# A change to a kernel

A Trainium2 kernel in raw Bass. Each change is traced through the code before it is run; then its result is given, and at the end why.

## The inputs

From the reference program:

~~~python
kernel_name = 'mk_gnn_preln_d1_gnn_r8_eb6b12'
_drawn_inputs = setup_inputs
def setup_inputs(seed: int=0):
    np.random.seed(seed)
    _w = jnp.asarray
    def _rec_inputs():
        import jax
        import jax.numpy as jnp
        _gk = jax.random.key(seed)
        x = -0.0003713 + 1 * jax.random.normal(jax.random.fold_in(_gk, 1), (12500, 128), jnp.float32)
        src = jax.random.randint(jax.random.fold_in(_gk, 2), (400000,), 0, 12500, jnp.int32)
        dst = jnp.minimum((12500 * jax.random.uniform(jax.random.fold_in(_gk, 3), (400000,)) ** 2.0).astype(jnp.int32), 99999)
        _o = jnp.argsort(dst, stable=True)
        src = src[_o]
        dst = dst[_o]
        edge_attr_64 = -8.16379e-05 + 0.999858 * jax.random.normal(jax.random.fold_in(_gk, 12), (400000, 64), jnp.float32)
        return (x, src, dst, edge_attr_64)
    x, src, dst, edge_attr_64 = _rec_inputs()
    def _L0_gnn_setup():
        import jax, jax.numpy as jnp
        import numpy as np
        N_NODES = 12500
        N_EDGES = 200000
        NDIM_IN = 128
        EDIMS = 64
        NDIM_OUT = 128
        NUM_HEADS = 4
        HEAD_DIM = NDIM_OUT // NUM_HEADS
        key = jax.random.key(seed)
        ks = jax.random.split(key, 10)
        in_dim = NDIM_IN + EDIMS
        b1 = float(np.sqrt(6.0 / (in_dim + NDIM_OUT)))
        b2 = float(np.sqrt(6.0 / (NDIM_OUT + NDIM_OUT)))
        bav = float(np.sqrt(6.0 / (NUM_HEADS + HEAD_DIM)))
        return {'nfeats': jax.random.normal(ks[0], (N_NODES, NDIM_IN), dtype=jnp.float32), 'efeats': jax.random.normal(ks[1], (N_EDGES, EDIMS), dtype=jnp.float32), 'src': jax.random.randint(ks[2], (N_EDGES,), 0, N_NODES, dtype=jnp.int32), 'dst': jax.random.randint(ks[3], (N_EDGES,), 0, N_NODES, dtype=jnp.int32), 'W_proj_w': jax.random.uniform(ks[4], (NDIM_OUT, in_dim), jnp.float32, -b1, b1), 'W_proj_b': jnp.zeros((NDIM_OUT,), jnp.float32), 'attn_vec': jax.random.uniform(ks[5], (NUM_HEADS, HEAD_DIM), jnp.float32, -bav, bav), 'W_out_w': jax.random.uniform(ks[6], (NDIM_OUT, NDIM_OUT), jnp.float32, -b2, b2), 'W_out_b': jnp.zeros((NDIM_OUT,), jnp.float32), 'ln_gamma': jnp.ones((NDIM_OUT,), jnp.float32), 'ln_beta': jnp.zeros((NDIM_OUT,), jnp.float32)}
    _L0_gnn_all = _L0_gnn_setup()
    _L0_gnn_in = {k: v for k, v in _L0_gnn_all.items() if k in ('W_proj_w', 'W_proj_b', 'attn_vec', 'W_out_w', 'W_out_b', 'ln_gamma', 'ln_beta')}
    del _L0_gnn_all
    return {'x': x, 'src': src, 'dst': dst, 'edge_attr_64': edge_attr_64, 'L0_gnn_W_proj_w': _L0_gnn_in['W_proj_w'], 'L0_gnn_W_proj_b': _L0_gnn_in['W_proj_b'], 'L0_gnn_attn_vec': _L0_gnn_in['attn_vec'], 'L0_gnn_W_out_w': _L0_gnn_in['W_out_w'], 'L0_gnn_W_out_b': _L0_gnn_in['W_out_b'], 'L0_gnn_ln_gamma': _L0_gnn_in['ln_gamma'], 'L0_gnn_ln_beta': _L0_gnn_in['ln_beta']}
def setup_inputs(seed=0):
    import zlib
    import numpy as np
    out = dict(_drawn_inputs(seed))
    spreads = {'L0_gnn_W_proj_b': (0.0, 0.1),
     'L0_gnn_W_out_b': (0.0, 0.1),
     'L0_gnn_ln_gamma': (1.0, 0.2),
     'L0_gnn_ln_beta': (0.0, 0.1)}
    factors = {}
    for name, (base, spread) in spreads.items():
        noise = np.random.default_rng([zlib.crc32(name.encode()), seed]).standard_normal(out[name].shape)
        drawn = base * np.exp(spread * noise) if base else spread * noise
        out[name] = jnp.asarray(drawn.astype(out[name].dtype))
    for name, factor in factors.items():
        out[name] = (out[name] * factor).astype(out[name].dtype)
    return out
~~~

## The kernel

This version passes the check below. Parts that the changes do not touch are left out, as marked.

~~~python
from contextlib import ExitStack
import concourse.bass as bass
from concourse import mybir
P = 128
HEADS = 4
D = 128
ED = 64
HD = D // HEADS
TW = D + HEADS
UW = TW + 1
TILES = 25
GH = HEADS * TILES
SE = TILES * P
CT = 3
CHUNKS = -(-TILES // CT)
LAG = 6
BIG = 1.0e30
EPS = 1e-5
UNROLL = 4
GRP = 4
ALU = mybir.AluOpType
ACT = mybir.ActivationFunctionType
F32 = mybir.dt.float32
# ... lines 24 to 38 stand in the diff
    LEFT = range(2 + TURNS * UNROLL, NS)
    with ExitStack() as ctx:
        def sb(name, shape, dt=F32):
# ... lines 42 to 49 stand in the diff
        agg_ps = ps[2:5]
        lt_ps, pw_ps, sm_ps = ps[5], ps[6], ps[7]
        UC = max((BLK + 1) * UW, NC * TW)
        U = sb("U", [P, UC])
        h = sb("h", [P, NC * D])
        WK = max(2 * TILES * UW + 2 * SE, 4 * SE + 1, NC * D)
        work = sb("work", [P, WK])
        G = [work[:, q * TILES * UW:(q + 1) * TILES * UW].rearrange("p (t w) -> p t w", w=UW) for q in range(2)]
        ef_sb = [work[0:ED, 2 * TILES * UW + q * SE:2 * TILES * UW + (q + 1) * SE] for q in range(2)]
        ncrel_all = sb("ncrel_all", [P, TILES, NS])
# ... lines 60 to 80 left out
        hot = sb("hot", [1, P])
        dr = sb("dr", [1, HEADS])
        dr2 = sb("dr2", [1, HEADS])
# ... lines 84 to 91 stand in the diff
        wx = sb("wx", [P, TW])
        we = sb("we", [ED, TW])
        wnat = sb("wnat", [P, D + ED])
        ablk = sb("ablk", [P, HEADS])
        bcol = sb("bcol", [P, 1])
        bwide = sb("bwide", [P, P])
        ones = sb("ones", [P, P])
        bias = sb("bias", [P, TW])
        wo = sb("wo", [P, D])
# ... lines 101 to 114 stand in the diff
        boffs = sb("boffs", [P, TILES], I32)
        base = sb("base", [P, TILES])
        ids_flat = ncrel_all[:].rearrange("p t s -> p (t s)")
        LB = BLK * HEADS
# ... lines 119 to 121 left out
        rowf = ids_flat[:, 2 * LB + BLK:2 * LB + 2 * BLK] if TILES * NS >= 10 * BLK else sb("rowf", [P, BLK])
        rowi = sb("rowi", [P, BLK], I32)
        s_w = sem("s_w")
        s_blk = sem("s_blk")
# ... lines 126 to 142 stand in the diff
        s_z = sem("s_z")
        s_u0 = sem("s_u0")
# ... lines 145 to 170 left out
        s_agg = sem("s_agg")
        s_acc = sem("s_acc")
# ... lines 173 to 232 stand in the diff
                    sp.wait_ge(s_add, (s - 1) * CHUNKS)
                    settle(sp)
# ... lines 235 to 243 left out
                if peel and s == 0:
                    sp.wait_ge(s_boff, 16)
                settle(sp)
                sp.dma_start(boff[q][:], boff_dram[bass.ds(s, 1), :]).then_inc(s_off[q], 16)
                if not peel or s >= 2:
                    sp.wait_ge(s_r, (s - 1) * 5)
                    settle(sp)
# ... lines 251 to 259 stand in the diff
            for s in LEFT:
# ... lines 261 to 279 stand in the diff
            pool.wait_ge(s_const, 1)
            pool.affine_select(out=ident[:], in_=ones[:], compare_op=ALU.is_equal, fill=0.0, base=0,
                               pattern=[[-1, P]], channel_multiplier=1).then_inc(s_const, 1)
            pool.affine_select(out=tri[:], in_=ones[:], compare_op=ALU.is_gt, fill=0.0, base=0,
# ... lines 284 to 290 stand in the diff
                    if not isinstance(s, int) or s >= 2:
                        pool.wait_ge(s_agg, (s - 2) * TILES + chunk_tiles(c)[-1] + 1)
# ... lines 293 to 299 left out
            with nc.Fori(0, TURNS, engines=(pool.engine,), hint_back_edge=True) as k:
                for j in range(UNROLL):
                    gathers(k * UNROLL + 2 + j, j % 2, k * (UNROLL // 2) + 1 + j // 2)
            for s in LEFT:
# ... lines 304 to 362 stand in the diff
                peel = isinstance(s, int)
                if c == 0:
# ... lines 365 to 367 left out
                bank = e_ps[(q * CHUNKS + c) % 2]
                for i, t in enumerate(chunk_tiles(c)):
                    mm = pe.matmul(bank[:, i * TW:(i + 1) * TW], ef_sb[q][:, t * P:(t + 1) * P], we[:],
                                   start=True, stop=True)
                mm.then_inc(s_e, 1)
            def attention(u, step):
                if step == 0:
# ... lines 375 to 377 left out
                    pe.transpose(lt_ps[0:GH, 0:P], lc[:], ident[:]).then_inc(s_lt, 1)
                if step == 1:
                    pe.wait_ge(s_sc1, 2 * u + 2)
                    pe.wait_ge(s_cut, 4 * u + 4)
                    for i, col in enumerate((pre[:, P - 1:P], cutmin[:, 0:1], suf[:, 0:1], cutmin[:, 1:2])):
                        mm = pe.transpose(sm_ps[0:1, i * GH:(i + 1) * GH], col, ident[0:GH, 0:GH])
# ... lines 384 to 438 left out
            for s in LEFT:
                period(s, s % 2, s // 2, more=s + 1 < NS)
            period(NS, NS % 2, 0, new=False, more=False)
# ... lines 442 to 531 stand in the diff
            dve.wait_ge(s_u0, 2)
            def add_chunk(s, q, turn, c):
# ... lines 534 to 537 left out
                dve.tensor_tensor(rows, rows,
                                  e_ps[(q * CHUNKS + c) % 2][:, 0:len(ts) * TW].rearrange("p (t w) -> p t w", w=TW),
                                  ALU.add).then_inc(s_add, 1)
            def node_ids(s, q):
# ... lines 542 to 545 left out
                dve.tensor_tensor(started[:], cur, before, ALU.not_equal).then_inc(s_id, 1)
# ... lines 547 to 664 left out
            def period(s, q, turn, offs, new=True, att=True, old=True, cur=True):
                if old and offs is None:
                    offs = offsets(q, turn - 1)
                for c in range(CHUNKS):
# ... lines 669 to 699 left out
                        node_ids(s, q)
                    if new and c == 6:
# ... lines 702 to 707 stand in the diff
                    offs = period(k * UNROLL + 2 + j, j % 2, k * (UNROLL // 2) + 1 + j // 2, offs if j else None)
            for i, s in enumerate(LEFT):
                offs = period(s, s % 2, s // 2, offs if i else None)
# ... lines 711 to 716 stand in the diff
            dve.tensor_scalar(den3, ub[:, :, D:TW], 1.0 / BIG, None, ALU.max).then_inc(s_n, 1)
            dve.tensor_scalar(empty[:], ub[:, :, D], 0.0, float(4 * N), ALU.is_equal, ALU.mult).then_inc(s_n, 1)
            dve.wait_ge(s_n, 2)
            dve.reciprocal(rden[:], den[:]).then_inc(s_n, 1)
            dve.tensor_tensor(rowf[:], empty[:], ub[:, :, UW - 1], ALU.add).then_inc(s_n, 1)
            dve.wait_ge(s_n, 4)
            dve.tensor_copy(rowi[:], rowf[:]).then_inc(s_n, 1)
            dve.wait_ge(s_n, 5)
            for b in range(BLK):
# ... lines 726 to 777 stand in the diff
                    act.wait_ge(s_sel, (s - 1) * CHUNKS)
                    act.wait_ge(s_r, (s - 1) * 5)
                act.copy(ncrel[q][:], ncrel_all[:, :, bass.ds(s, 1)].rearrange("p t o -> p (t o)")).then_inc(s_ncr, 1)
            def select(v, q, cc):
# ... lines 782 to 788 left out
                for i, t in enumerate(ts):
                    act.activation(dist[par][:, i, :], iota[:], ACT.Abs, bias=ncrel[q][:, t:t + 1]).then_inc(s_dist, 1)
# ... lines 791 to 794 left out
                act.activation(sel[cc % 3][:, 0:len(ts), :], dist[par][:, 0:len(ts), :], ACT.Relu,
                               bias=1.0, scale=-1.0).then_inc(s_sel, 1)
# ... lines 797 to 823 left out
            with nc.Fori(0, TURNS, engines=(act.engine,), hint_back_edge=True) as k:
                for j in range(UNROLL):
                    period(k * UNROLL + 2 + j, j % 2)
            for s in LEFT:
# ... lines 828 to 846 stand in the diff
    ns = E // SE
    padded = np.pad(dst, 1, constant_values=-1)
    t = lambda a: a.reshape(ns, TILES, P).transpose(0, 2, 1)
    meta = np.concatenate([t(src), t(dst), t(padded[:E])], axis=2)
    after = lambda n, k: padded[k::n][:E // n, None]
# ... lines 852 to 856 left out
    named = dict(x=x, meta=meta, seg=seg, dq=dq, ef=ef, w_nat=W_proj_w, w_t=W_proj_w.T, b_proj=row(W_proj_b),
                 attn=attn_vec, wo_t=W_out_w.T, b_out=row(W_out_b), gamma=row(ln_gamma), beta=row(ln_beta))
    return {f"in_{k}": np.ascontiguousarray(v) for k, v in named.items()}
def kernel(**inputs):
# ... lines 861 to 863 left out
    ins = {k.replace("L0_gnn_", ""): np.asarray(v) for k, v in inputs.items()}
# ... lines 865 to 870 left out
~~~

## The check

Each version is built for the chip and then run in the instruction-level simulator with its race detector on. The run must end, and the outputs must be finite and agree with the reference within bounds. A version can fail by a data race, a semaphore race, a deadlock, NaN or inf, wrong values, a read of memory that it has not written, or a refusal by the build. The simulator fills memory that was never written with NaN and refuses most reads of bytes that still belong to an earlier tile.

## Change 1, to the kernel above

~~~diff
--- before.py
+++ after.py
@@ -24,15 +24,13 @@
 I32 = mybir.dt.int32
 def chunk_tiles(c):
     return range(c * CT, min(c * CT + CT, TILES))
-def node_rows(n):
-    return max(p for p in range(1, P + 1) if n % p == 0)
 def gnn_layer(nc, x, meta, seg, dq, ef, w_nat, w_t, b_proj, attn, wo_t, b_out, gamma, beta, out):
     N = x.shape[0]
     NS = meta.shape[0]
-    NP = node_rows(N)
-    NC = N // NP
-    assert 3 + UNROLL <= NS <= P and NC % GRP == 0
-    NG = NC // GRP
+    NC = -(-N // P)
+    FULL = N // P
+    assert 3 + UNROLL <= NS <= P and NC > GRP
+    NG = -(-NC // GRP)
     BLK = -(-min(N, NS * SE) // P)
     NT = NS * TILES
     TURNS = (NS - 3) // UNROLL
@@ -42,8 +40,8 @@
             return ctx.enter_context(nc.sbuf_tensor(name, shape, dt))
         def sem(name):
             return ctx.enter_context(nc.semaphore(name))
-        table = nc.dram_tensor("table_dram", (N, TW), F32, kind="Internal").ap()
-        neigh = nc.dram_tensor("neigh_dram", (N, D), F32, kind="Internal").ap()
+        table = nc.dram_tensor("table_dram", (NC * P, TW), F32, kind="Internal").ap()
+        neigh = nc.dram_tensor("neigh_dram", (NC * P, D), F32, kind="Internal").ap()
         boff_dram = nc.dram_tensor("boff_dram", (NS, TILES), I32, kind="Internal").ap()
         ps = [ctx.enter_context(nc.psum_tensor(f"ps{i}", [P, 512], F32)) for i in range(8)]
         e_ps = ps[0:2]
@@ -84,8 +82,9 @@
         rr = sb("rr", [1, HEADS])
         r1 = sb("r1", [1, HEADS])
         fac = sb("fac", [P, HEADS])
-        dist = [sb(f"dist{i}", [P, CT, 2 * P]) for i in range(2)]
-        sel = [sb(f"sel{i}", [P, CT, 2 * P]) for i in range(3)]
+        selmem = sb("selmem", [P, 5 * CT * 2 * P])
+        mats = [selmem[:, i * CT * 2 * P:(i + 1) * CT * 2 * P].rearrange("p (t n) -> p t n", n=2 * P) for i in range(5)]
+        dist, sel = mats[0:2], mats[2:5]
         ident = sb("ident", [P, P])
         tri = sb("tri", [P, P])
         iota = sb("iota", [P, 2 * P])
@@ -101,14 +100,15 @@
         bo = sb("bo", [1, D])
         gam = sb("gam", [P, D])
         bet = sb("bet", [P, D])
-        stats = sb("stats", [P, GRP, 6])
+        stats = sb("stats", [P, 2, GRP, 6])
         mv = sb("mv", [P, NC, 2])
         sd = sb("sd", [P, NC])
         rstd = sb("rstd", [P, NC])
         nmr = sb("nmr", [P, NC])
+        eps = sb("eps", [P, 1])
         colT = [sb(f"colT{i}", [P, GRP * P]) for i in range(2)]
-        act_o = [sel[i][:].rearrange("p t n -> p (t n)")[:, 0:GRP * D] for i in range(2)]
-        res = [dist[i][:].rearrange("p t n -> p (t n)")[:, 0:GRP * D] for i in range(2)]
+        act_o = [selmem[:, i * GRP * D:(i + 1) * GRP * D] for i in range(4)]
+        res = [selmem[:, i * GRP * D:(i + 1) * GRP * D] for i in range(4, 7)]
         off = sb("off", [P, 1])
         cst = sb("cst", [P, TILES], I32)
         bint = sb("bint", [P, TILES], I32)
@@ -126,17 +126,22 @@
         s_pass = {e: sem(f"s_pass{i}") for i, e in enumerate(
             (nc.sync.engine, nc.gpsimd.engine, nc.tensor.engine, nc.vector.engine))}
         s_const = sem("s_const")
-        s_x = sem("s_x")
         s_dq = sem("s_dq")
-        s_a = sem("s_a")
+        s_wc = sem("s_wc")
         s_aw = sem("s_aw")
+        s_h0 = sem("s_h0")
+        s_st = sem("s_st")
+        s_sq = sem("s_sq")
+        s_nm = sem("s_nm")
         s_ac = sem("s_ac")
         s_hT = sem("s_hT")
         s_hTc = sem("s_hTc")
         s_hp = sem("s_hp")
         s_tab = sem("s_tab")
         s_tout = sem("s_tout")
+        s_first = sem("s_first")
         s_seg = sem("s_seg")
+        s_rel = sem("s_rel")
         s_segt = sem("s_segt")
         s_segc = sem("s_segc")
         s_boff = sem("s_boff")
@@ -173,60 +178,59 @@
         s_usc = sem("s_usc")
         s_n = sem("s_n")
         s_nb = sem("s_nb")
-        s_sca = sem("s_sca")
-        s_zin = sem("s_zin")
-        s_y = sem("s_y")
+        s_w0 = sem("s_w0")
+        s_xd = sem("s_xd")
+        s_sca = [sem(f"s_sca{i}") for i in range(4)]
+        s_zin = [sem(f"s_zin{i}") for i in range(4)]
         s_yT = sem("s_yT")
         s_yTc = sem("s_yTc")
         s_o = sem("s_o")
         s_re = sem("s_re")
-        s_dv = sem("s_dv")
-        s_sq = sem("s_sq")
+        s_dst = sem("s_dst")
+        s_dsq = sem("s_dsq")
+        s_dnm = sem("s_dnm")
+        s_norm = sem("s_norm")
         s_res = sem("s_res")
-        s_out = [sem(f"s_out{i}") for i in range(2)]
+        s_out = [sem(f"s_out{i}") for i in range(3)]
         block = ctx.enter_context(nc.Block())
-        x_cols = x.rearrange("(p c) d -> p (c d)", c=NC)
-        out_cols = out.rearrange("(p c) d -> p (c d)", c=NC)
-        XL = 5 if NC % 5 == 0 and (NC // 5) % GRP == 0 else 1
-        XC = NC // XL
+        def cols_of(dram, c0, c1):
+            return dram[c0 * P:c1 * P, :].rearrange("(c p) d -> p c d", p=P)
+        def cols_in(sbuf, c0, c1, w=D):
+            return sbuf[:, c0 * w:c1 * w].rearrange("p (c d) -> p c d", d=w)
+        def group(g):
+            return g * GRP, min(GRP, NC - g * GRP)
+        x_cuts = [0] + list(range(GRP, NC - 4 * GRP, 5 * GRP)) + [NC]
+        x_piece = [max(i for i in range(len(x_cuts) - 1) if x_cuts[i] <= g * GRP) for g in range(NG)]
+        s_x = [sem(f"s_x{i}") for i in range(len(x_cuts) - 1)]
+        TP = 5
         WLOADS = 13
         dq_v = work[:, 0:SE + 1].bitcast(I32)
         st_v = work[:, SE + 1:2 * SE + 1]
         c_v = work[:, 2 * SE + 1:3 * SE + 1]
         nc_v = work[:, 3 * SE + 1:4 * SE + 1]
-        BPT = 512 // NS if NS >= 8 else 4
-        BT = min(BPT, 4)
+        BT = min(512 // NS, 4)
         NBT = -(-TILES // BT)
-        SB_STEPS = 9
+        SCAN_SLOT, BASE_SLOT, IDS_SLOT = 2, 5, 8
+        SLOTS = max(NG + 4, IDS_SLOT + NBT + 1)
+        def load_nodes(eng, dst, c0, c1, arrived):
+            if min(c1, FULL) > c0:
+                eng.dma_start(cols_in(dst, c0, min(c1, FULL)), cols_of(x, c0, min(c1, FULL))).then_inc(arrived, 16)
+            if c1 > FULL:
+                eng.dma_start(dst[0:N - FULL * P, FULL * D:NC * D], x[FULL * P:N, :]).then_inc(arrived, 16)
+        def count_nodes(c0, c1):
+            return (min(c1, FULL) > c0) + (c1 > FULL)
+        def scattered(g):
+            return sum(max(0, min(GRP, BLK - GRP * i)) for i in range(g % 4, g + 1, 4))
         def settle(eng):
             eng.sem_inc(s_pass[eng.engine], 1)
         @block.sync
         def _(sp):
-            for c in range(XL):
-                sp.dma_start(h[0:NP, c * XC * D:(c + 1) * XC * D],
-                             x_cols[:, c * XC * D:(c + 1) * XC * D]).then_inc(s_x, 16)
-                sp.wait_ge(s_x, 16 * (c + 1))
-                if c == 0:
-                    sp.dma_start(wnat[:], w_nat).then_inc(s_w, 16)
-                    sp.dma_start(wx[:, 0:D], w_t[0:D, :]).then_inc(s_w, 16)
-                    sp.dma_start(we[:, 0:D], w_t[D:D + ED, :]).then_inc(s_w, 16)
-                    sp.wait_ge(s_blk, 1)
-                    for i in range(HEADS):
-                        sp.dma_start(ablk[i * HD:(i + 1) * HD, i:i + 1],
-                                     attn[i:i + 1, :].rearrange("a d -> d a")).then_inc(s_w, 16)
-                    sp.dma_start(bcol[:], b_proj.rearrange("a d -> d a")).then_inc(s_w, 16)
-                    sp.dma_start(bias[:, 0:D], b_proj.to_broadcast([P, D])).then_inc(s_w, 16)
-                    sp.dma_start(wo[:], wo_t).then_inc(s_w, 16)
-                    sp.dma_start(bo[:], b_out).then_inc(s_w, 16)
-                    sp.dma_start(gam[:], gamma.to_broadcast([P, D])).then_inc(s_w, 16)
-                    sp.dma_start(bet[:], beta.to_broadcast([P, D])).then_inc(s_w, 16)
+            for i in range(len(x_cuts) - 1):
+                if x_cuts[i + 1] == NC:
+                    sp.wait_ge(s_h0, 1)
+                load_nodes(sp, h, x_cuts[i], x_cuts[i + 1], s_x[i])
+                if i == 0:
                     sp.dma_start(dq_v[0:NS, :], dq).then_inc(s_dq, 16)
-            sp.wait_ge(s_seg, 8)
-            sp.dma_start(boff_dram, boffs[0:NS, :]).then_inc(s_boff, 16)
-            sp.wait_ge(s_tab, NG)
-            sp.dma_start(table.rearrange("(p c) w -> p (c w)", c=NC), U[0:NP, 0:NC * TW]).then_inc(s_tout, 16)
-            sp.wait_ge(s_u0, 1)
-            sp.dma_start(neigh.rearrange("(p c) d -> p (c d)", c=NC), U[0:NP, 0:NC * D]).then_inc(s_z, 16)
             def loads(s, q):
                 peel = isinstance(s, int)
                 if not peel or s >= 2:
@@ -251,9 +255,17 @@
                     sp.wait_ge(s_cut, (s - 1) * 4)
                 settle(sp)
                 sp.dma_start(seg_sb[q][:], seg[bass.ds(s, 1)].rearrange("o r e -> (o r) e")).then_inc(s_seg_in[q], 16)
+            sp.wait_ge(s_seg, 6)
+            sp.dma_start(boff_dram, boffs[0:NS, :]).then_inc(s_boff, 16)
+            for g in range(0, NG, TP):
+                sp.wait_ge(s_tab, min(g + TP, NG))
+                c0, c1 = g * GRP, min((g + TP) * GRP, NC)
+                sp.dma_start(cols_of(table, c0, c1), cols_in(U, c0, c1, TW)).then_inc(s_tout, 16)
             sp.wait_ge(s_segt, 1 + NBT)
             loads(0, 0)
             loads(1, 1)
+            sp.wait_ge(s_u0, 1)
+            sp.dma_start(cols_of(neigh, 0, NC), cols_in(U, 0, NC)).then_inc(s_z, 16)
             with nc.Fori(0, TURNS, engines=(sp.engine,), hint_back_edge=True) as k:
                 for j in range(UNROLL):
                     loads(k * UNROLL + 2 + j, j % 2)
@@ -261,19 +273,29 @@
                 loads(s, s % 2)
             sp.wait_ge(s_agg, NT)
             sp.wait_ge(s_add, NS * CHUNKS)
-            sp.dma_start(work[0:NP, 0:NC * D], x_cols).then_inc(s_x, 16)
-            sp.wait_ge(s_sca, 16 * BLK)
-            for c in range(XL):
-                sp.dma_start(U[0:NP, c * XC * D:(c + 1) * XC * D],
-                             neigh.rearrange("(p c) d -> p (c d)", c=NC)[:, c * XC * D:(c + 1) * XC * D]
-                             ).then_inc(s_zin, 16)
-                sp.wait_ge(s_zin, 16 * (c + 1))
-            for g in range(NG):
-                sp.wait_ge(s_res, 3 * (g + 1))
-                sp.dma_start(out_cols[:, g * GRP * D:(g + 1) * GRP * D],
-                             res[g % 2][0:NP, :]).then_inc(s_out[g % 2], 16)
-            for i in range(2):
-                sp.wait_ge(s_out[i], 16 * ((NG + 1 - i) // 2))
+            load_nodes(sp, work, 0, FULL, s_xd)
+            if NC > FULL:
+                sp.wait_ge(s_w0, 1)
+                load_nodes(sp, work, FULL, NC, s_xd)
+            STORE_LAG = 6
+            for g in range(NG + STORE_LAG):
+                if g < NG:
+                    if g * GRP < BLK:
+                        sp.wait_ge(s_sca[g % 4], 16 * scattered(g))
+                    c0, k = group(g)
+                    sp.dma_start(cols_in(U, c0, c0 + k), cols_of(neigh, c0, c0 + k)).then_inc(s_zin[g % 4], 16)
+                if g >= STORE_LAG:
+                    j = g - STORE_LAG
+                    c0, k = group(j)
+                    sp.wait_ge(s_res, 3 * (j + 1))
+                    full = min(k, FULL - c0)
+                    if full > 0:
+                        sp.dma_start(cols_of(out, c0, c0 + full), cols_in(res[j % 3], 0, full)).then_inc(s_out[j % 3], 16)
+                    if full < k:
+                        sp.dma_start(out[FULL * P:N, :],
+                                     res[j % 3][0:N - FULL * P, full * D:k * D]).then_inc(s_out[j % 3], 16)
+            for i in range(3):
+                sp.wait_ge(s_out[i], 16 * sum(count_nodes(group(j)[0], sum(group(j))) for j in range(i, NG, 3)))
         @block.gpsimd
         def _(pool):
             pool.memset(ones[:], 1.0).then_inc(s_const, 1)
@@ -284,7 +306,12 @@
                                pattern=[[1, P]], channel_multiplier=-1).then_inc(s_const, 1)
             pool.iota(iota[:], pattern=[[1, 2 * P]], base=0, channel_multiplier=0,
                       allow_small_or_imprecise_dtypes=True).then_inc(s_const, 1)
-            pool.wait_ge(s_tout, 16)
+            pool.wait_ge(s_seg, 7)
+            pool.tensor_tensor(nc_v[0:NS, :].rearrange("p (t e) -> p t e", e=P),
+                               base[0:NS, :].unsqueeze(2).to_broadcast([NS, TILES, P]),
+                               c_v[0:NS, :].rearrange("p (t e) -> p t e", e=P), ALU.subtract).then_inc(s_rel, 1)
+            pool.wait_ge(s_segt, 1 + NBT)
+            pool.wait_ge(s_tout, 16 * -(-NG // TP))
             def gathers(s, q, turn):
                 pool.wait_ge(s_meta[q], (turn + 1) * 16)
                 for c in range(CHUNKS):
@@ -304,59 +331,60 @@
                 gathers(s, s % 2, s // 2)
             pool.wait_ge(s_z, 16)
             for b in range(BLK):
+                g = b // GRP
+                if b % GRP == 0 and g >= 4:
+                    pool.wait_ge(s_sca[g % 4], 16 * scattered(g - 4))
                 pool.wait_ge(s_nb, b + 1)
                 pool.indirect_dma_start(neigh, bass.IndirectOffsetOnAxis(ap=rowi[:, b:b + 1], axis=0),
                                         U[:, b * UW:b * UW + D], None,
-                                        bounds_check=N - 1, oob_is_err=False).then_inc(s_sca, 16)
-            for c in range(XL):
-                pool.wait_ge(s_zin, 16 * (c + 1))
-                for g in range(c * XC // GRP, (c + 1) * XC // GRP):
-                    a, e = g * GRP * D, (g + 1) * GRP * D
-                    pool.tensor_tensor(h[0:NP, a:e], h[0:NP, a:e], U[0:NP, a:e], ALU.add).then_inc(s_y, 1)
+                                        bounds_check=N - 1, oob_is_err=False).then_inc(s_sca[g % 4], 16)
         @block.tensor
         def _(pe):
             pe.wait_ge(s_const, 4)
             pe.wait_ge(s_w, 16 * WLOADS)
             pe.matmul(ps[7][:, 0:HEADS], wnat[:, 0:D], ablk[:], start=True, stop=True)
             pe.matmul(ps[7][0:ED, 4:4 + HEADS], wnat[:, D:D + ED], ablk[:], start=True, stop=True)
-            pe.wait_ge(s_a, 2)
+            pe.wait_ge(s_wc, 2)
             pe.matmul(ps[7][:, 8:8 + HEADS], bwide[:], ablk[:], start=True, stop=True).then_inc(s_aw, 1)
-            def turn_group(g, src, ready, value, done, free, freed):
-                pe.wait_ge(ready, value)
+            def transposes(g):
+                c0, k = group(g)
+                pe.wait_ge(s_ac, g + 1)
                 if g >= 2:
-                    pe.wait_ge(free, freed)
-                for i in range(GRP):
-                    j = (g * GRP + i) * D
-                    mm = pe.transpose(ps[g % 2][:, i * NP:(i + 1) * NP], src[0:NP, j:j + D], ident[0:NP, 0:NP])
-                mm.then_inc(done, 1)
-            def rows_group(g):
+                    pe.wait_ge(s_hTc, g - 1)
+                for i in range(k):
+                    mm = pe.transpose(ps[g % 2][:, i * P:(i + 1) * P], h[:, (c0 + i) * D:(c0 + i + 1) * D], ident[:])
+                mm.then_inc(s_hT, 1)
+            def table_rows(g):
                 pe.wait_ge(s_hTc, g + 1)
                 if g == 0:
-                    pe.wait_ge(s_a, 5)
+                    pe.wait_ge(s_wc, 5)
                 if g >= 2:
                     pe.wait_ge(s_tab, g - 1)
-                for i in range(GRP):
+                for i in range(group(g)[1]):
                     bank = ps[2 + 2 * (g % 2) + i // 2]
-                    mm = pe.matmul(bank[0:NP, (i % 2) * TW:(i % 2) * TW + TW],
-                                   colT[g % 2][:, i * NP:(i + 1) * NP], wx[:], start=True, stop=True)
+                    mm = pe.matmul(bank[:, (i % 2) * TW:(i % 2) * TW + TW],
+                                   colT[g % 2][:, i * P:(i + 1) * P], wx[:], start=True, stop=True)
                 mm.then_inc(s_hp, 1)
-            for g in range(NG + 1):
-                if g < NG:
-                    turn_group(g, h, s_ac, g + 1, s_hT, s_hTc, g - 1)
-                if g >= 1:
-                    rows_group(g - 1)
-            pe.wait_ge(s_seg, 2)
-            pe.matmul(ps[6][0:NS, 0:1], tri[0:NS, 0:NS], c_v[0:NS, SE - 1:SE], start=True, stop=True).then_inc(s_segt, 1)
-            pe.wait_ge(s_seg, SB_STEPS)
-            for b in range(NBT):
-                if b >= 2:
-                    pe.wait_ge(s_segc, b - 1)
-                if b < 2:
-                    pe.wait_ge(s_hTc, NG)
-                for i, t in enumerate(range(b * BT, min(b * BT + BT, TILES))):
-                    mm = pe.transpose(ps[b % 2][:, i * NS:(i + 1) * NS], nc_v[0:NS, t * P:(t + 1) * P],
-                                      ident[0:NS, 0:NS])
-                mm.then_inc(s_segt, 1)
+            for sl in range(SLOTS):
+                if sl < NG:
+                    transposes(sl)
+                if 1 <= sl <= NG:
+                    table_rows(sl - 1)
+                if sl == SCAN_SLOT + 1:
+                    pe.wait_ge(s_seg, 1)
+                    pe.wait_ge(s_wc, 5)
+                    pe.matmul(ps[6][0:NS, 0:1], tri[0:NS, 0:NS], c_v[0:NS, SE - 1:SE], start=True,
+                              stop=True).then_inc(s_segt, 1)
+                b = sl - IDS_SLOT
+                if 0 <= b < NBT:
+                    if b == 0:
+                        pe.wait_ge(s_rel, 1)
+                    if b >= 2:
+                        pe.wait_ge(s_segc, b - 1)
+                    for i, t in enumerate(range(b * BT, min(b * BT + BT, TILES))):
+                        mm = pe.transpose(ps[6 + b % 2][:, i * NS:(i + 1) * NS], nc_v[0:NS, t * P:(t + 1) * P],
+                                          ident[0:NS, 0:NS])
+                    mm.then_inc(s_segt, 1)
             pe.wait_ge(s_segc, NBT)
             pe.wait_ge(s_tab, NG)
             def edge_part(s, q, turn, c):
@@ -442,90 +470,111 @@
             period(NS + 1, (NS + 1) % 2, 0, new=False, att=False, cur=False, more=False)
             for g in range(NG + 1):
                 if g < NG:
-                    turn_group(g, h, s_y, g + 1, s_yT, s_yTc, g - 1)
+                    c0, k = group(g)
+                    pe.wait_ge(s_zin[g % 4], 16 * (g // 4 + 1))
+                    if g >= 2:
+                        pe.wait_ge(s_yTc, g - 1)
+                    for i in range(k):
+                        yT, cols = ps[g % 2][:, i * P:(i + 1) * P], slice((c0 + i) * D, (c0 + i + 1) * D)
+                        pe.matmul(yT, h[:, cols], ident[:], start=True, stop=False)
+                        mm = pe.matmul(yT, U[:, cols], ident[:], start=False, stop=True)
+                    mm.then_inc(s_yT, 1)
                 if g >= 1:
                     j = g - 1
                     pe.wait_ge(s_yTc, j + 1)
                     if j >= 2:
                         pe.wait_ge(s_re, j - 1)
-                    for i in range(GRP):
-                        o = ps[2 + j % 2][0:NP, i * D:(i + 1) * D]
-                        pe.matmul(o, ones[0:1, 0:NP], bo[0:1, :], start=True, stop=False)
-                        mm = pe.matmul(o, colT[j % 2][:, i * NP:(i + 1) * NP], wo[:], start=False, stop=True)
+                    for i in range(group(j)[1]):
+                        o = ps[2 + j % 2][:, i * D:(i + 1) * D]
+                        pe.matmul(o, ones[0:1, :], bo[0:1, :], start=True, stop=False)
+                        mm = pe.matmul(o, colT[j % 2][:, i * P:(i + 1) * P], wo[:], start=False, stop=True)
                     mm.then_inc(s_o, 1)
         @block.vector
         def _(dve):
             dve.memset(ablk[:], 0.0).then_inc(s_blk, 1)
-            dve.wait_ge(s_w, 16 * WLOADS)
-            dve.wait_ge(s_const, 4)
-            dve.memset(rowi[:], 0).then_inc(s_a, 1)
-            dve.tensor_scalar(bwide[:], ones[:], bcol[:, 0:1], None, ALU.mult).then_inc(s_a, 1)
-            dve.wait_ge(s_aw, 1)
-            dve.tensor_copy(wx[:, D:TW], ps[7][:, 0:HEADS]).then_inc(s_a, 1)
-            dve.tensor_copy(we[:, D:TW], ps[7][0:ED, 4:4 + HEADS]).then_inc(s_a, 1)
-            dve.tensor_copy(bias[:, D:TW], ps[7][:, 8:8 + HEADS]).then_inc(s_a, 1)
-            dve.wait_ge(s_a, 5)
-            def moments(g, src, cols, chain, n0):
-                n = n0
-                for i in range(GRP):
-                    dve.bn_stats(stats[0:NP, i, :], src(i)).then_inc(chain, 1)
-                n += GRP
-                dve.wait_ge(chain, n)
-                for i in range(GRP):
-                    dve.bn_aggr(mv[0:NP, cols + i, :], stats[0:NP, i, :]).then_inc(chain, 1)
-                n += GRP
-                dve.wait_ge(chain, n)
-                dve.tensor_scalar(sd[0:NP, cols:cols + GRP], mv[0:NP, cols:cols + GRP, 1], EPS, None,
-                                  ALU.add).then_inc(chain, 1)
-                return n + 1
-            def inverse(cols, sq, value, chain, n):
-                dve.wait_ge(sq, value)
-                dve.reciprocal(rstd[0:NP, cols:cols + GRP], sd[0:NP, cols:cols + GRP]).then_inc(chain, 1)
-                dve.wait_ge(chain, n + 1)
-                dve.scalar_tensor_tensor(out=nmr[0:NP, cols:cols + GRP], in0=mv[0:NP, cols:cols + GRP, 0],
-                                         scalar=-1.0, in1=rstd[0:NP, cols:cols + GRP],
-                                         op0=ALU.mult, op1=ALU.mult).then_inc(chain, 1)
-                return n + 2
+            dve.memset(eps[:], EPS)
+            dve.memset(h[:, (NC - 1) * D:NC * D], 0.0).then_inc(s_h0, 1)
+            def weight_columns(step):
+                if step == 0:
+                    dve.wait_ge(s_w, 16 * WLOADS)
+                    dve.wait_ge(s_const, 4)
+                    dve.memset(rowi[:], 0).then_inc(s_wc, 1)
+                    dve.tensor_scalar(bwide[:], ones[:], bcol[:, 0:1], None, ALU.mult).then_inc(s_wc, 1)
+                if step == 1:
+                    dve.wait_ge(s_aw, 1)
+                    dve.tensor_copy(wx[:, D:TW], ps[7][:, 0:HEADS]).then_inc(s_wc, 1)
+                    dve.tensor_copy(we[:, D:TW], ps[7][0:ED, 4:4 + HEADS]).then_inc(s_wc, 1)
+                    dve.tensor_copy(bias[:, D:TW], ps[7][:, 8:8 + HEADS]).then_inc(s_wc, 1)
+                    dve.wait_ge(s_wc, 5)
+            def bn_stats(g, src, done):
+                for i in range(group(g)[1]):
+                    ins = dve.bn_stats(stats[:, g % 2, i, :], src[:, i * D:(i + 1) * D])
+                ins.then_inc(done, 1)
+            def bn_aggr(g, done):
+                c0, k = group(g)
+                dve.wait_ge(done, 2 * g + 1)
+                for i in range(k):
+                    ins = dve.bn_aggr(mv[:, c0 + i, :], stats[:, g % 2, i, :])
+                ins.then_inc(done, 1)
+            def inverse(g, sqrt_done, done):
+                c0, k = group(g)
+                dve.wait_ge(sqrt_done, g + 1)
+                dve.reciprocal(rstd[:, c0:c0 + k], sd[:, c0:c0 + k]).then_inc(done, 1)
+            def minus_mean(g, done):
+                c0, k = group(g)
+                dve.wait_ge(done, 2 * g + 1)
+                dve.scalar_tensor_tensor(out=nmr[:, c0:c0 + k], in0=mv[:, c0:c0 + k, 0], scalar=-1.0,
+                                         in1=rstd[:, c0:c0 + k], op0=ALU.mult, op1=ALU.mult).then_inc(done, 1)
             def store_rows(g):
                 dve.wait_ge(s_hp, g + 1)
-                for half in range(2):
-                    bank = ps[2 + 2 * (g % 2) + half]
-                    c0 = (g * GRP + 2 * half) * TW
+                c0, k = group(g)
+                for i in range(0, k, 2):
+                    n = min(2, k - i)
                     ins = dve.tensor_tensor(
-                        U[0:NP, c0:c0 + 2 * TW].rearrange("p (t w) -> p t w", w=TW),
-                        bank[0:NP, 0:2 * TW].rearrange("p (t w) -> p t w", w=TW),
-                        bias[0:NP, :].unsqueeze(1).to_broadcast([NP, 2, TW]), ALU.add)
+                        cols_in(U, c0 + i, c0 + i + n, TW),
+                        ps[2 + 2 * (g % 2) + i // 2][:, 0:n * TW].rearrange("p (t w) -> p t w", w=TW),
+                        bias[:].unsqueeze(1).to_broadcast([P, n, TW]), ALU.add)
                 ins.then_inc(s_tab, 1)
-            n = 5
-            for g in range(NG):
-                c0 = g * GRP
-                dve.wait_ge(s_x, 16 * (c0 // XC + 1))
-                n = moments(g, lambda i: h[0:NP, (c0 + i) * D:(c0 + i + 1) * D], c0, s_a, n)
-                n = inverse(c0, s_sq, g + 1, s_a, n)
-                if g >= 1:
-                    store_rows(g - 1)
-            store_rows(NG - 1)
-            STEPS_A = n
-            dve.wait_ge(s_dq, 16)
-            dve.tensor_tensor(st_v[0:NS, :], dq_v[0:NS, 1:SE + 1], dq_v[0:NS, 0:SE], ALU.not_equal).then_inc(s_seg, 1)
-            dve.wait_ge(s_seg, 1)
-            dve.tensor_tensor_scan(c_v[0:NS, :], st_v[0:NS, :], st_v[0:NS, :], 0.0, ALU.add, ALU.max).then_inc(s_seg, 1)
-            dve.wait_ge(s_segt, 1)
-            dve.tensor_copy(off[0:NS, :], ps[6][0:NS, 0:1]).then_inc(s_seg, 1)
-            dve.wait_ge(s_seg, 3)
-            dve.tensor_scalar(c_v[0:NS, :], c_v[0:NS, :], off[0:NS, 0:1], -1.0, ALU.add, ALU.add).then_inc(s_seg, 1)
-            dve.wait_ge(s_seg, 4)
-            dve.tensor_copy(cst[0:NS, :], c_v[0:NS, 0:SE:P]).then_inc(s_seg, 1)
-            dve.wait_ge(s_seg, 5)
-            dve.tensor_scalar(bint[0:NS, :], cst[0:NS, :], 7, None, ALU.logical_shift_right).then_inc(s_seg, 1)
-            dve.wait_ge(s_seg, 6)
-            dve.tensor_scalar(base[0:NS, :], bint[0:NS, :], float(P), None, ALU.mult).then_inc(s_seg, 1)
-            dve.tensor_scalar(boffs[0:NS, :], bint[0:NS, :], float(UW), None, ALU.mult).then_inc(s_seg, 1)
-            dve.wait_ge(s_seg, 8)
-            dve.tensor_tensor(nc_v[0:NS, :].rearrange("p (t e) -> p t e", e=P),
-                              base[0:NS, :].unsqueeze(2).to_broadcast([NS, TILES, P]),
-                              c_v[0:NS, :].rearrange("p (t e) -> p t e", e=P), ALU.subtract).then_inc(s_seg, 1)
-            dve.wait_ge(s_tout, 16)
+            def block_offsets():
+                dve.wait_ge(s_segt, 1)
+                dve.tensor_copy(off[0:NS, :], ps[6][0:NS, 0:1]).then_inc(s_seg, 1)
+                dve.wait_ge(s_seg, 2)
+                dve.tensor_scalar(base[0:NS, :], c_v[0:NS, 0:SE:P], off[0:NS, 0:1], -1.0, ALU.add, ALU.add).then_inc(s_seg, 1)
+                dve.wait_ge(s_seg, 3)
+                dve.tensor_copy(cst[0:NS, :], base[0:NS, :]).then_inc(s_seg, 1)
+                dve.wait_ge(s_seg, 4)
+                dve.tensor_scalar(bint[0:NS, :], cst[0:NS, :], 7, None, ALU.logical_shift_right).then_inc(s_seg, 1)
+                dve.wait_ge(s_seg, 5)
+                dve.tensor_scalar(base[0:NS, :], bint[0:NS, :], float(P), None, ALU.mult)
+                dve.tensor_scalar(boffs[0:NS, :], bint[0:NS, :], float(UW), None, ALU.mult).then_inc(s_seg, 1)
+                dve.wait_ge(s_seg, 6)
+                dve.tensor_scalar(base[0:NS, :], base[0:NS, :], off[0:NS, 0:1], 1.0, ALU.subtract, ALU.add).then_inc(s_seg, 1)
+            for sl in range(SLOTS):
+                if sl < NG:
+                    c0, k = group(sl)
+                    i = x_piece[sl]
+                    dve.wait_ge(s_x[i], 16 * count_nodes(x_cuts[i], x_cuts[i + 1]))
+                    bn_stats(sl, h[:, c0 * D:(c0 + k) * D], s_st)
+                if 1 <= sl <= NG:
+                    inverse(sl - 1, s_sq, s_nm)
+                if sl < NG:
+                    bn_aggr(sl, s_st)
+                if 1 <= sl <= NG:
+                    minus_mean(sl - 1, s_nm)
+                if sl in (0, 1):
+                    weight_columns(sl)
+                if 3 <= sl < NG + 3:
+                    store_rows(sl - 3)
+                if sl == SCAN_SLOT - 1:
+                    dve.wait_ge(s_dq, 16)
+                    dve.tensor_tensor(st_v[0:NS, :], dq_v[0:NS, 1:SE + 1], dq_v[0:NS, 0:SE],
+                                      ALU.not_equal).then_inc(s_first, 1)
+                if sl == SCAN_SLOT:
+                    dve.wait_ge(s_first, 1)
+                    dve.tensor_tensor_scan(c_v[0:NS, :], st_v[0:NS, :], st_v[0:NS, :], 0.0, ALU.add, ALU.max).then_inc(s_seg, 1)
+                if sl == BASE_SLOT:
+                    block_offsets()
+            dve.wait_ge(s_tout, 16 * -(-NG // TP))
             dve.memset(U[:], 0.0).then_inc(s_u0, 1)
             dve.memset(ext[:], -BIG).then_inc(s_u0, 1)
             dve.wait_ge(s_segt, 1 + NBT)
@@ -702,6 +751,7 @@
                         cuts(s, q, turn)
                 return offs
             period(0, 0, 0, None, att=False, old=False, cur=False)
+            dve.wait_ge(s_z, 16)
             period(1, 1, 0, None, old=False)
             with nc.Fori(0, TURNS, engines=(dve.engine,), hint_back_edge=True) as k:
                 for j in range(UNROLL):
@@ -711,6 +761,9 @@
             offs = period(NS, NS % 2, NS // 2, offs, new=False)
             period(NS + 1, (NS + 1) % 2, (NS + 1) // 2, offs, new=False, att=False, cur=False)
             dve.wait_ge(s_acc, NT)
+            dve.wait_ge(s_agg, NT)
+            if NC > FULL:
+                dve.memset(work[:, FULL * D:NC * D], 0.0).then_inc(s_w0, 1)
             ub = U[:, 0:BLK * UW].rearrange("p (b w) -> p b w", w=UW)
             den3 = den[:].rearrange("p (b h) -> p b h", h=HEADS)
             rden3 = rden[:].rearrange("p (b h) -> p b h", h=HEADS)
@@ -726,52 +779,77 @@
                 num = ub[:, b, 0:D].rearrange("p (h d) -> p h d", h=HEADS)
                 dve.tensor_tensor(num, num, rden3[:, b, :].unsqueeze(2).to_broadcast([P, HEADS, HD]),
                                   ALU.mult).then_inc(s_nb, 1)
-            dve.wait_ge(s_x, 16 * (XL + 1))
-            n = 0
-            for g in range(NG):
-                c0 = g * GRP
-                dve.wait_ge(s_re, g + 1)
-                n = moments(g, lambda i: act_o[g % 2][0:NP, i * D:(i + 1) * D], c0, s_dv, n)
-                n = inverse(c0, s_sq, NG + g + 1, s_dv, n)
-                dve.wait_ge(s_dv, n)
-                if g >= 2:
-                    dve.wait_ge(s_out[g % 2], 16 * (g // 2))
-                for i in range(GRP):
-                    dve.tensor_scalar(act_o[g % 2][0:NP, i * D:(i + 1) * D], act_o[g % 2][0:NP, i * D:(i + 1) * D],
-                                      rstd[0:NP, c0 + i:c0 + i + 1], nmr[0:NP, c0 + i:c0 + i + 1],
-                                      ALU.mult, ALU.add).then_inc(s_dv, 1)
-                n += GRP
-                dve.wait_ge(s_dv, n)
-                r3 = res[g % 2][0:NP, :].rearrange("p (t d) -> p t d", d=D)
-                a3 = act_o[g % 2][0:NP, :].rearrange("p (t d) -> p t d", d=D)
-                dve.tensor_tensor(r3, a3, gam[0:NP, :].unsqueeze(1).to_broadcast([NP, GRP, D]), ALU.mult).then_inc(s_res, 1)
-                dve.wait_ge(s_res, 3 * g + 1)
-                dve.tensor_tensor(r3, r3, bet[0:NP, :].unsqueeze(1).to_broadcast([NP, GRP, D]), ALU.add).then_inc(s_res, 1)
-                dve.wait_ge(s_res, 3 * g + 2)
-                dve.tensor_tensor(res[g % 2][0:NP, :], res[g % 2][0:NP, :],
-                                  work[0:NP, c0 * D:(c0 + GRP) * D], ALU.add).then_inc(s_res, 1)
+            for sl in range(NG + 3):
+                j = sl - 3
+                if j >= 0:
+                    c0, k = group(j)
+                    r, a = cols_in(res[j % 3], 0, k), cols_in(act_o[j % 4], 0, k)
+                if sl < NG:
+                    dve.wait_ge(s_re, sl + 1)
+                    bn_stats(sl, act_o[sl % 4], s_dst)
+                if j >= 0:
+                    dve.wait_ge(s_norm, j + 1)
+                    if j >= 3:
+                        dve.wait_ge(s_out[j % 3], 16 * (j // 3))
+                    dve.tensor_tensor(r, a, gam[:].unsqueeze(1).to_broadcast([P, k, D]), ALU.mult).then_inc(s_res, 1)
+                if 1 <= sl <= NG:
+                    inverse(sl - 1, s_dsq, s_dnm)
+                if j >= 0:
+                    dve.wait_ge(s_res, 3 * j + 1)
+                    dve.tensor_tensor(r, r, bet[:].unsqueeze(1).to_broadcast([P, k, D]), ALU.add).then_inc(s_res, 1)
+                if sl < NG:
+                    bn_aggr(sl, s_dst)
+                if 1 <= sl <= NG:
+                    minus_mean(sl - 1, s_dnm)
+                if j >= 0:
+                    dve.wait_ge(s_res, 3 * j + 2)
+                    if j == 0:
+                        dve.wait_ge(s_xd, 16 * (1 + (NC > FULL)))
+                    dve.tensor_tensor(r, r, cols_in(work, c0, c0 + k), ALU.add).then_inc(s_res, 1)
         @block.scalar
         def _(act):
-            per = 2 * GRP + 3
-            for g in range(NG):
-                c0 = g * GRP
-                act.wait_ge(s_a, 5 + per * g + 2 * GRP + 1)
-                act.sqrt(sd[0:NP, c0:c0 + GRP], sd[0:NP, c0:c0 + GRP]).then_inc(s_sq, 1)
-                act.wait_ge(s_a, 5 + per * (g + 1))
-                for i in range(GRP):
-                    col = h[0:NP, (c0 + i) * D:(c0 + i + 1) * D]
-                    ins = act.activation(col, col, ACT.Relu, bias=nmr[0:NP, c0 + i:c0 + i + 1],
-                                         scale=rstd[0:NP, c0 + i:c0 + i + 1])
-                ins.then_inc(s_ac, 1)
-                act.wait_ge(s_hT, g + 1)
-                if g >= 2:
-                    act.wait_ge(s_hp, g - 1)
-                act.copy(colT[g % 2][:, 0:GRP * NP], ps[g % 2][:, 0:GRP * NP]).then_inc(s_hTc, 1)
-            for b in range(NBT):
-                act.wait_ge(s_segt, b + 2)
-                t0, t1 = b * BT, min(b * BT + BT, TILES)
-                act.copy(ncrel_all[:, t0:t1, :],
-                         ps[b % 2][:, 0:(t1 - t0) * NS].rearrange("p (t s) -> p t s", s=NS)).then_inc(s_segc, 1)
+            act.dma_start(wnat[:], w_nat).then_inc(s_w, 16)
+            act.dma_start(wx[:, 0:D], w_t[0:D, :]).then_inc(s_w, 16)
+            act.dma_start(we[:, 0:D], w_t[D:D + ED, :]).then_inc(s_w, 16)
+            act.wait_ge(s_blk, 1)
+            for i in range(HEADS):
+                act.dma_start(ablk[i * HD:(i + 1) * HD, i:i + 1],
+                              attn[i:i + 1, :].rearrange("a d -> d a")).then_inc(s_w, 16)
+            act.dma_start(bcol[:], b_proj.rearrange("a d -> d a")).then_inc(s_w, 16)
+            act.dma_start(bias[:, 0:D], b_proj.to_broadcast([P, D])).then_inc(s_w, 16)
+            act.dma_start(wo[:], wo_t).then_inc(s_w, 16)
+            act.dma_start(bo[:], b_out).then_inc(s_w, 16)
+            act.dma_start(gam[:], gamma.to_broadcast([P, D])).then_inc(s_w, 16)
+            act.dma_start(bet[:], beta.to_broadcast([P, D])).then_inc(s_w, 16)
+            act.wait_ge(s_h0, 1)
+            def deviations(g, moments, done):
+                c0, k = group(g)
+                act.wait_ge(moments, 2 * g + 2)
+                act.activation(sd[:, c0:c0 + k], mv[:, c0:c0 + k, 1], ACT.Sqrt, bias=eps[:, 0:1]).then_inc(done, 1)
+            def columns(g, ready, done):
+                act.wait_ge(ready, g + 1)
+                n = group(g)[1] * P
+                act.copy(colT[g % 2][:, 0:n], ps[g % 2][:, 0:n]).then_inc(done, 1)
+            for sl in range(SLOTS):
+                if sl < NG:
+                    deviations(sl, s_st, s_sq)
+                if 1 <= sl <= NG:
+                    c0, k = group(sl - 1)
+                    act.wait_ge(s_nm, 2 * (sl - 1) + 2)
+                    for i in range(c0, c0 + k):
+                        col = h[:, i * D:(i + 1) * D]
+                        ins = act.activation(col, col, ACT.Relu, bias=nmr[:, i:i + 1], scale=rstd[:, i:i + 1])
+                    ins.then_inc(s_ac, 1)
+                if 2 <= sl < NG + 2:
+                    if sl >= 4:
+                        act.wait_ge(s_hp, sl - 3)
+                    columns(sl - 2, s_hT, s_hTc)
+                b = sl - IDS_SLOT - 1
+                if 0 <= b < NBT:
+                    act.wait_ge(s_segt, b + 2)
+                    t0, t1 = b * BT, min(b * BT + BT, TILES)
+                    act.copy(ncrel_all[:, t0:t1, :],
+                             ps[6 + b % 2][:, 0:(t1 - t0) * NS].rearrange("p (t s) -> p t s", s=NS)).then_inc(s_segc, 1)
             act.wait_ge(s_segc, NBT)
             def ids_of(s, q):
                 if not isinstance(s, int) or s >= 2:
@@ -828,19 +906,29 @@
                 period(s, s % 2)
             period(NS, NS % 2, new=False)
             period(NS + 1, (NS + 1) % 2, new=False, att=False, cur=False)
-            perd = 3 * GRP + 3
-            for g in range(NG):
-                c0 = g * GRP
-                act.wait_ge(s_yT, g + 1)
-                if g >= 2:
-                    act.wait_ge(s_o, g - 1)
-                act.copy(colT[g % 2][:, 0:GRP * NP], ps[g % 2][:, 0:GRP * NP]).then_inc(s_yTc, 1)
-                act.wait_ge(s_o, g + 1)
-                if g >= 2:
-                    act.wait_ge(s_res, 3 * (g - 1) - 2)
-                act.activation(act_o[g % 2][0:NP, :], ps[2 + g % 2][0:NP, 0:GRP * D], ACT.Relu).then_inc(s_re, 1)
-                act.wait_ge(s_dv, perd * g + 2 * GRP + 1)
-                act.sqrt(sd[0:NP, c0:c0 + GRP], sd[0:NP, c0:c0 + GRP]).then_inc(s_sq, 1)
+            for sl in range(NG + 3):
+                if sl < NG:
+                    if sl >= 2:
+                        act.wait_ge(s_o, sl - 1)
+                    columns(sl, s_yT, s_yTc)
+                if 1 <= sl <= NG:
+                    j = sl - 1
+                    act.wait_ge(s_o, j + 1)
+                    if j >= 4:
+                        act.wait_ge(s_res, 3 * (j - 4) + 1)
+                    act.activation(act_o[j % 4][:, 0:group(j)[1] * D], ps[2 + j % 2][:, 0:group(j)[1] * D],
+                                   ACT.Relu).then_inc(s_re, 1)
+                if 2 <= sl < NG + 2:
+                    deviations(sl - 2, s_dst, s_dsq)
+                if sl >= 3:
+                    j = sl - 3
+                    c0, k = group(j)
+                    act.wait_ge(s_dnm, 2 * j + 2)
+                    for i in range(k):
+                        col = act_o[j % 4][:, i * D:(i + 1) * D]
+                        ins = act.activation(col, col, ACT.Identity, bias=nmr[:, c0 + i:c0 + i + 1],
+                                             scale=rstd[:, c0 + i:c0 + i + 1])
+                    ins.then_inc(s_norm, 1)
 def arrange(x, src, dst, edge_attr_64, W_proj_w, W_proj_b, attn_vec, W_out_w, W_out_b, ln_gamma, ln_beta):
     import numpy as np
     E = src.shape[0]
~~~

### Trace

1. The hunks in order.
 - Shapes: 128 nodes per column. N=12500 gives NC=98, FULL=97 (last column 84 rows), NG=25 (last group 2 columns), BLK=98, NS=125.
 - `table`, `neigh` grow to NC*P rows.
 - `selmem` replaces `dist`/`sel`; four `act_o` and three `res` alias it. `stats` doubles, `eps` is new.
 - Semaphores: `s_x[i]`, `s_sca[4]`, `s_zin[4]`, `s_out[3]`, `s_st`, `s_nm`, `s_rel`, `s_xd`, `s_w0` and others.
 - SP: x in pieces, table in five stores, the `neigh` zeroing moved after two loads, a tail of loads and stores with `STORE_LAG = 6`.
 - Pool: `nc_v` subtraction, scatters spread over four semaphores.
 - PE, DVE, ACT: head and tail become slot pipelines; weight loads move to ACT; ids use `ps[6]`/`ps[7]`; y is summed in PSUM.

2. Shapes and aliases. `selmem` is 5*3*256=3840 columns; `act_o` takes 0..2047 and `res` 2048..3583, so both fit. U has max(99*133, 98*132)=13167 columns. `x_cuts` is [0,4,24,44,64,98]; every cut is a multiple of 4, so no group spans two pieces. The last piece has two DMAs and its wait is 32, the full total. Column 97 is zeroed by `dve.memset(h[:, (NC - 1) * D:NC * D], 0.0)` before SP passes `sp.wait_ge(s_h0, 1)`, so its partitions 84..127 are written. `eps` is set just before it on the same DVE queue, and ACT waits `s_h0`.

3. Does the head pipeline stall or overwrite? At slot sl DVE runs stats(sl), inverse(sl-1), aggr(sl), minus_mean(sl-1), store_rows(sl-3). inverse(sl-1) needs `s_sq` >= sl, from ACT's slot sl-1, which needs only aggr(sl-1). ACT `columns(sl-2)` needs transposes(sl-2), which need `s_ac` from ACT slot sl-1. Its colT reuse needs `s_hp` >= sl-3, which is table_rows(sl-4). PE table_rows(g) waits `s_tab` >= g-1, so the two of banks 2..5 that it writes have been emptied. Slot 3's scan matmul needs DVE slot 2; DVE slot 5 needs that matmul. No cycle. Last group: k=2, one half-store of n=2.

4. Are the ids right? `s_seg` counts scan 1, off 2, base 3, cst 4, bint 5, boffs 6, last base 7. Final base is 128*bint - off + 1, so `nc_v` = base - c equals the old 128*bint - (c+off-1). Pool reads and writes SBUF only, after `s_seg` 7. The first `base` multiply has no increment, but boffs follows it on the strictly FIFO DVE queue and `s_seg` 6 is waited. NBT is 7; bank 6+b%2 is reused after `s_segc` >= b-1. The DVE reads of ps[6] and ps[7] precede `s_rel` through `s_seg` 7. `work` is refilled only after `s_segt` 8. Closed.

5. Table and zeroing. The five table stores share `s_tout`, and both waiters ask for 80, the whole total, so partial counts cannot satisfy them. The memset of U follows it. The zeroing DMA reads U after `s_u0` 1, and DVE waits `s_z` before period 1, while period 0 has `old=False`. The accumulation lines are left out; from the printed flags, U is not accumulated before then.

6. Can a `neigh` load read rows before their scatter? Destinations are sorted, and U holds distinct nodes by rank, so the node of rank r is at least r. Rows of group g come only from scatter groups 0..g. SP waits `16 * scattered(g)` on each lane in order, which covers all of those. Within lane 0, pool waits scattered(0)=4 before starting group 4, so `s_sca[0]` reaches 64 only through group 0. That count is sound.

7. Does the load overwrite a scatter source? Load g fills U columns 512g..512g+511. The first block of group g+1 starts at 133*4*(g+1)=532(g+1), beyond 512(g+1). Only finished groups are overlaid. Closed.

8. `s_zin` counts. SP issues `.then_inc(s_zin[g % 4], 16)`, and PE waits `pe.wait_ge(s_zin[g % 4], 16 * (g // 4 + 1))`. SP's first trips: loads 0, 1, 2, 3, 4, 5, each after its scatter wait, then at g=6 load 6 followed by `sp.wait_ge(s_res, 3)`. Load 0 and load 4 both add to `s_zin[0]`. PE's wait for group 0 is 16. Does anything put load 4 after load 0's arrival? Load 4 waits `s_sca[0]` >= 128, which comes from scatters of groups 0 and 4. Those wait `s_nb` and `s_sca`, never `s_zin`. SP itself waits no `s_zin`; the old `sp.wait_ge(s_zin, 16 * (c + 1))` was removed. So nothing orders them.

9. Could queue order save it? Both loads leave SP's queue. The Trainium skill's DMA page states that completion is not FIFO per issuing engine, that a DMA's 16 counts come from up to 16 independently finishing engines, and that two DMAs in flight on one semaphore can fill each other's count. So some counts of load 4 may complete the 16 while part of load 0 is missing, and PE would multiply stale U.

10. Middle and last trips. Before issuing load g, SP has waited `s_res` for group g-7 at most; the load that must have arrived is g-4. For g=12 the wait covers group 5 and the needed one is 8. For g=24 it covers 17, needed 20. Four semaphores with a lag of six never supply the order.

11. Remaining tail. `s_out`: DVE waits store j-3 before writing `res[j % 3]`, and store j follows that write, so the lane is ordered. Group 24 makes two stores, counted by `count_nodes`. `s_xd` is waited at 32, its total. `work` column 97 is zeroed after `s_agg` NT and loaded after `s_w0`. PE finishes each y pair before the next `start=True` in that bank, so clearing bits loses nothing. `act_o` reuse waits `s_res` 3(j-4)+1, the gamma read. DVE slot sl needs ACT slot sl+1 for `s_re` and `s_dsq`, which needs only DVE slot sl-1. No stall.

12. Weighing. The arithmetic, aliases and slot pipelines close. The one fault is `s_zin`: increments of loads g and g+4 are unordered, and the wait for g can be met by either. A data race on U is its consequence, but the wait itself is at fault first. In a given run scatter time may separate loads 0 and 4, so a detector that watches only actual arrivals could miss it. The forecast is a semaphore race at the tail's first waits on `s_zin`.

Verdict before the run: it fails with a semaphore race (chance of passing: 32 in 100).

### Result

The version failed with a semaphore race.

~~~text
SemaphoreRace: SP (I-336) increments semaphore 186:s_zin0 from 16 to 32 and is not ordered after PE (I-3881)'s wait for it >= 16, which can be met by SP (I-328) (incremented it to 16) and also by this update: on hardware the wait may pass after either.
~~~

## Trying a fix

Step 8 found this: I-328 is load 0, I-336 load 4, and I-3881 the PE wait for `s_zin0` at 16. SP must wait for load g-4's full count before issuing load g; a wait there keeps four lanes. The `s_sca` and `s_out` lanes already have such waits.

~~~diff
--- before.py
+++ after.py
@@ -283,4 +283,6 @@
                     if g * GRP < BLK:
                         sp.wait_ge(s_sca[g % 4], 16 * scattered(g))
+                    if g >= 4:
+                        sp.wait_ge(s_zin[g % 4], 16 * (g // 4))
                     c0, k = group(g)
                     sp.dma_start(cols_in(U, c0, c0 + k), cols_of(neigh, c0, c0 + k)).then_inc(s_zin[g % 4], 16)
~~~

Lane g % 4 holds g // 4 earlier loads, so SP passes `16 * (g // 4)` only when all have landed. Load g then increments after every increment that PE's earlier wait counted, up to group 24's 112. The new wait needs only loads already issued, so it cannot deadlock. The remaining risk is a second fault in the rewritten tail or in left-out lines that this race hid; the printed counts of `s_sca`, `s_out`, `s_xd` and `s_res` close. Chance of passing: 84 in 100.

The patched version passed the check.

The run confirms that the race is gone and that nothing behind it fails the check; the patched version was not run on a chip. The patch cures the fault. "SP must wait for load g-4's full count" is too strong: seven rotating `s_zin` semaphores would also do, since the printed `s_res` waits order load g after group g-7. Given up is the overlap of loads 4, 5 and 6 with loads 0, 1 and 2.

## Why change 1 failed

The rule is that of a wait for at least a count: an increment that it did not count is safe if it is ordered after the wait, or after the increments that the wait counted. Load 4 had neither order. The earlier kernel kept one load in flight: SP ran `sp.wait_ge(s_zin, 16 * (c + 1))` after each load, and the change removed it.

A chip could be harmed (not run). The Trainium skill's DMA page records stale data from two DMAs in flight on one semaphore. PE could then multiply parts of `U` that load 0 has not yet written.

The trace in hindsight. The forecast was right; step 8 decided it, with loads 0 and 4 on `s_zin[0]`.

Step 2: "every cut is a multiple of 4" is wrong; the final cut is 98. It ends the last group, so nothing follows.

Step 10: "never supply the order" is wrong. The `s_res` wait for group g-7 is met in DVE slot g-4, after `dve.wait_ge(s_re, sl + 1)`, and so after PE consumed group g-4. For g=12 that is group 8, for g=24 group 20. Only loads 4, 5 and 6 lacked the order, so step 12's "loads g and g+4 are unordered" is too wide. In the patched version the new wait adds order for those three loads alone.

Step 3: "needs only aggr(sl-1)" omits what ACT waits for in its slots up to sl-2, namely `s_nm`, `s_hT`, `s_hp` and, from slot 9, `s_segt`; none of those waits needs DVE slot sl, so there is still no cycle. Step 11: "needs only DVE slot sl-1" omits PE's `s_yT` and `s_o`.

Step 5 leaned on left-out accumulation lines. Step 12's doubt whether the detector would see it is settled.

To carry over. When loads are spread over a few rotating semaphores and the issuer's wait after each load is dropped, check that each reuse of a semaphore comes after the consumer's wait on the previous load or after that load's full count, following waits through other engines.
